# A change to a kernel

A Trainium2 kernel in raw Bass. Each change is traced through the code before it is run; then its result is given, and at the end why.

## The inputs

From the reference program:

~~~python
kernel_name = 'mk_flamingo_gated_d4_seqx_r4_48f84c'
~~~

The reference program's inputs, by name, type and shape:

~~~text
x: float32 [8, 256, 512]
fside_S2_0: float32 [256]
ctx_2048: float32 [8, 256, 512]
mask_SxS2_bc0: bool [256, 256]
mask_BxS2_bk0: bool [8, 256]
g_xattn: float32 [4]
g_ffn: float32 [4]
L0_xattn_k: float32 [32, 512]
L0_ffn_W_up: float32 [2048, 512]
L0_ffn_W_gate: float32 [2048, 512]
L0_ffn_W_down: float32 [512, 2048]
L1_xattn_w: float32 [512]
L1_xattn_u: float32 [512]
L1_ffn_weight: float32 [512, 512]
L1_ffn_scale_weight: float32 [512]
L1_ffn_bias: float32 [512]
L2_xattn_Wq: float32 [512, 512]
L2_xattn_bq: float32 [512]
L2_xattn_Wk: float32 [128, 512]
L2_xattn_bk: float32 [128]
L2_xattn_Wv: float32 [128, 512]
L2_xattn_bv: float32 [128]
L2_xattn_Wo: float32 [512, 512]
L2_xattn_bo: float32 [512]
L2_ffn_W_syn: float32 [2048, 512]
L2_ffn_b_syn: float32 [2048]
L2_ffn_W_out: float32 [512, 2048]
L2_ffn_b_out: float32 [512]
L2_ffn_gamma: float32 [512]
L2_ffn_beta: float32 [512]
L3_xattn_wq: float32 [512, 2048]
L3_xattn_wk: float32 [512, 512]
L3_xattn_wv: float32 [512, 512]
L3_xattn_wo: float32 [2048, 512]
L3_xattn_wk_ctx: float32 [512, 512]
L3_xattn_wv_ctx: float32 [512, 512]
L3_xattn_q_norm_w: float32 [128]
L3_xattn_k_norm_w: float32 [128]
L3_ffn_up_weight: float32 [2048, 512]
L3_ffn_down_weight: float32 [512, 2048]
L3_ffn_up_scale: float32 [2048]
L3_ffn_down_scale: float32 [512]
L3_ffn_output_scale: float32 [1]
~~~

## The kernel

This version passes the check below. Parts that the changes do not touch are left out, as marked.

~~~python
import math
from contextlib import ExitStack
import numpy as np
import concourse.bass as bass
from concourse import mybir
F32 = mybir.dt.float32
F16 = mybir.dt.float16
BF16 = mybir.dt.bfloat16
U8 = mybir.dt.uint8
ALU = mybir.AluOpType
ACT = mybir.ActivationFunctionType
AX = mybir.AxisListType
P = 128
B, S, D = 8, 256, 512
TT = S // P
KD = D // P
E = 2048
KE = E // P
NTILES = B * TT
PAIRS = B // 2
HC, HW = 32, 8
CH = 1024
LN_SCALE = 2048.0
NORM = 32768.0
LN_EPS = 1e-5
NEG = -1e30
class Chain:
    def __init__(self, eng, sem):
        self.eng, self.sem, self.total, self.at = eng, sem, 0, None
    def step(self, ins):
        self.total += 1
        ins.then_inc(self.sem, 1)
        return ins
    def settle(self):
        value = self.total if self.at is None else self.at + (self.total - self.start)
        self.eng.wait_ge(self.sem, value)
    def link(self, ins):
        self.step(ins)
        self.settle()
    def enter(self, i, per, trips, first=0):
        self.start, self.per, self.trips = self.total, per, trips
        self.at = i * per + (self.start - first * per)
    def leave(self):
        assert self.total - self.start == self.per, (self.total - self.start, self.per)
        self.total = self.start + self.per * self.trips
        self.at = None
def build(nc, t):
    ctx = ExitStack()
    with ctx:
        def sb(name, shape, dt=F32):
            return ctx.enter_context(nc.sbuf_tensor(name, shape, dt))
        def sem(name):
            return ctx.enter_context(nc.semaphore(name))
        X = sb("x_stream", [P, NTILES, D])
        area_a = sb("area_a", [P, 12288])
        area_b = sb("area_b", [P, 12288])
        area_c = sb("area_c", [P, 8192])
        area_g = sb("area_g", [P, 5120])
        xn = sb("xn", [P, 2, TT, D])
        xTh = sb("xT_high", [P, 2, KD, S], F16)
        xTl = sb("xT_low", [P, 2, KD, S], F16)
        stage = sb("stage", [P, 2, CH])
        ident = sb("ident", [P, P])
        identb = sb("ident_bf", [P, P], BF16)
        ones = sb("ones", [P, P])
        stats = sb("stats", [P, TT, 6])
        mv = sb("mean_var", [P, TT, 2])
        rstd = sb("rstd", [P, TT])
        half_pow = sb("half_pow", [P, 16])
        eps_col = sb("eps_col", [P, TT])
# ... lines 71 to 76 stand in the diff
            v = area[:, byte // 4:(byte + n + 3) // 4]
            if dt != F32:
                v = v.bitcast(dt)
            if len(shape) == 2:
                v = v.rearrange("p (a b) -> p a b", a=shape[0])
            if len(shape) == 3:
                v = v.rearrange("p (a b c) -> p a b c", a=shape[0], b=shape[1])
            return v
        names = {}
        def S1(name):
            k = names.setdefault(name, len(names))
            return sc[:, k:k + 1]
        sems = {}
        def sig(name):
            if name not in sems:
                sems[name] = sem(name)
            return sems[name]
        def at(i, par, per, k):
            if i is None:
                return k
            return i * (2 * per) + (par * per + k)
        block = ctx.enter_context(nc.Block())
        vT = view(area_b, 0, [KD * B, S]).rearrange("p (k b) s -> p k b s", k=KD)
        cT = view(area_c, 0, [KD * B, S]).rearrange("p (k b) s -> p k b s", k=KD)
        kv = view(area_b, 32768, [2, KD, 512])
        ctx_nat = view(area_g, 0, [2, TT, D])
        toep = view(area_g, 8192, [2, 512])
        skip_prod = view(area_g, 12288, [TT, D])
        conv_tmp = view(area_g, 16384, [2, 512])
        skip_mat = view(area_a, 0, [TT, P])
        block_mask = view(area_a, 1024, [P])
        skip_col = view(area_a, 1536, [TT])
        def fcount(i, par, sub, n, k):
            if i is None:
                return (8 * sub + par) * n + k
            return i * (2 * n) + ((8 * sub + par) * n + k)
        def front_norm(dve, chain, i, par, sub, xi, buf):
            for t_ in range(TT):
                chain.step(nc.vector.bn_stats(stats[:, t_, :], X[:, xi * TT + t_, :]))
            chain.settle()
            dve.sem_inc(sig("stats_seen"), 1)
            for t_ in range(TT):
                nc.vector.bn_aggr(mv[:, t_, :], stats[:, t_, :]).then_inc(sig("front_stats"), 1)
            dve.wait_ge(sig("front_rstd"), fcount(i, par, sub, 1, 1))
            for t_ in range(TT):
                nc.vector.tensor_scalar(xn[:, buf, t_, :], X[:, xi * TT + t_, :], mv[:, t_, 0:1], rstd[:, t_:t_ + 1],
                                        ALU.subtract, ALU.mult).then_inc(sig("xn_ready"), 1)
        def front_rstd(pool, pchain, i, par, sub):
            pool.wait_ge(sig("front_stats"), fcount(i, par, sub, TT, TT))
            pchain.link(nc.gpsimd.tensor_tensor(rstd[:, :], mv[:, :, 1], eps_col[:, :], ALU.add))
            nc.gpsimd.tensor_tensor(rstd[:, :], rstd[:, :], half_pow[:, 0:TT], ALU.pow).then_inc(sig("front_rstd"), 1)
        def front_transpose(pe, i, par, sub, buf):
            for t_ in range(TT):
                pe.wait_ge(sig("xn_ready"), fcount(i, par, sub, TT, t_ + 1))
                pe.wait_ge(sig("front_bank_free"), fcount(i, par, sub, TT, t_ + 1))
                for k in range(KD):
                    last = nc.tensor.transpose(psum[:, 0, k * P:(k + 1) * P], xn[:, buf, t_, k * P:(k + 1) * P], ident[:, :])
                last.then_inc(sig("xT_ready"), 1)
        def front_high(act, i, par, sub, buf):
            for t_ in range(TT):
                act.wait_ge(sig("xT_ready"), fcount(i, par, sub, TT, t_ + 1))
                nc.scalar.activation(xTh[:, buf, :, t_ * P:(t_ + 1) * P], psum[:, 0, :].rearrange("p (k n) -> p k n", k=KD),
                                     ACT.Copy, scale=LN_SCALE).then_inc(sig("xT_high_ready"), 1)
        def front_low(dve, i, par, sub, buf):
            for t_ in range(TT):
                dve.wait_ge(sig("xT_high_ready"), fcount(i, par, sub - 1, TT, t_ + 1))
                nc.vector.scalar_tensor_tensor(out=xTl[:, buf, :, t_ * P:(t_ + 1) * P],
                                               in0=psum[:, 0, :].rearrange("p (k n) -> p k n", k=KD), scalar=LN_SCALE,
                                               in1=xTh[:, buf, :, t_ * P:(t_ + 1) * P], op0=ALU.mult,
                                               op1=ALU.subtract).then_inc(sig("front_bank_free"), 1)
        def front_done(pe, i, par, sub):
            pe.wait_ge(sig("front_bank_free"), fcount(i, par, sub, TT, TT + 1))
        def following(i, par):
            return i * 2 + 1 if par == 0 else ((i + 1) & 3) * 2
        plan = []
        PREP_NO = {1: 1, 3: 2, 5: 3, 6: 4}
        NORM_NO = {3: 1, 6: 2}
        def add_prep(sub, mats):
            steps = []
            m0 = len(names)
            for k, m in enumerate(mats):
                if m[2] != "sign":
                    for c in range(m[1]):
                        steps.append((len(plan) + len(steps), 1, k, c))
            n1 = len(steps)
            for k, m in enumerate(mats):
                for c in range(m[1]):
# ... lines 164 to 180 stand in the diff
                if pas == 2 and kind == "split" and not scaled:
                    act.wait_ge(sig("prep_scalars"), NORM_NO[sub])
                    scaled = True
                act.wait_ge(sig(f"stage_loaded{j % 2}"), 16 * (j // 2 + 1))
                if pas == 1:
                    nc.scalar.activation(stage[:, j % 2, :], stage[:, j % 2, :], ACT.Abs if kind == "ternary" else ACT.Square,
                                         accum_out=part[:, col:col + 1]).then_inc(sig("stage_free"), 1)
                    col += 1
                elif kind == "split":
                    nc.scalar.activation(mats[k][3][:, c * CH:(c + 1) * CH], stage[:, j % 2, :], ACT.Copy,
                                         scale=S1(f"s_{mats[k][0]}")).then_inc(sig("prep_high"), 1)
                else:
                    nc.scalar.activation(mats[k][3][:, c * CH:(c + 1) * CH], stage[:, j % 2, :], ACT.Sign).then_inc(sig("stage_free"), 1)
        def prep_dve(dve, chain, prep, sub, hi_count):
            mats, steps, n1 = prep
            if n1:
                dve.wait_ge(sig("stage_free"), steps[0][0] + n1)
                col = 0
                nm = 0
                for m in mats:
                    if m[2] != "sign":
                        chain.step(nc.vector.reduce_sum(sc[:, 80 + nm:81 + nm], part[:, col:col + m[1]], AX.X))
                        col += m[1]
                        nm += 1
                chain.settle()
                nc.vector.tensor_copy(part[:, 24:24 + nm], sc[:, 80:80 + nm]).then_inc(sig("prep_sums"), 1)
                dve.wait_ge(sig("prep_total"), PREP_NO[sub])
                chain.link(nc.vector.tensor_scalar(sc[:, 80:80 + nm], psum[:, 7, 0:nm], 1e-30, None, ALU.max))
                if mats[0][2] == "ternary":
                    for k, m in enumerate(mats):
                        n = P * CH * m[1]
                        chain.step(nc.vector.tensor_scalar(S1(f"mean_{m[0]}"), psum[:, 7, k:k + 1], 1.0 / n, None, ALU.mult))
                        chain.step(nc.vector.tensor_scalar(S1(f"up_{m[0]}"), psum[:, 7, k:k + 1], 0.5 / n, 0.5e-8, ALU.mult, ALU.add))
                        chain.step(nc.vector.tensor_scalar(S1(f"dn_{m[0]}"), psum[:, 7, k:k + 1], -0.5 / n, -0.5e-8, ALU.mult, ALU.add))
                    chain.settle()
                else:
                    nc.vector.tensor_copy(sc[:, 88:88 + nm], sc[:, 80:80 + nm]).then_inc(sig("prep_squares"), 1)
                    dve.wait_ge(sig("prep_roots"), NORM_NO[sub])
                    for k, m in enumerate(mats):
                        chain.step(nc.vector.tensor_scalar(S1(f"s_{m[0]}"), sc[:, 88 + k:89 + k], NORM, None, ALU.mult))
                        chain.step(nc.vector.scalar_tensor_tensor(out=S1(f"inv_{m[0]}"), in0=sc[:, 88 + k:89 + k], scalar=1.0 / NORM,
                                                                  in1=sc[:, 80 + k:81 + k], op0=ALU.mult, op1=ALU.mult))
                    chain.settle()
                    nc.vector.tensor_copy(part[:, 24:25], part[:, 24:25]).then_inc(sig("prep_scalars"), 1)
            for j, pas, k, c in steps:
                if pas == 1 or mats[k][2] == "sign":
                    continue
                m = mats[k]
                if m[2] == "ternary":
                    dve.wait_ge(sig(f"stage_loaded{j % 2}"), 16 * (j // 2 + 1))
                    chain.link(nc.vector.tensor_scalar(prep_tmp[:, j % 2, :], stage[:, j % 2, :], S1(f"dn_{m[0]}"), None, ALU.is_lt))
                    nc.vector.scalar_tensor_tensor(out=m[3][:, c * CH:(c + 1) * CH], in0=stage[:, j % 2, :],
                                                   scalar=S1(f"up_{m[0]}"), in1=prep_tmp[:, j % 2, :], op0=ALU.is_gt,
                                                   op1=ALU.subtract).then_inc(sig("stage_free"), 1)
                else:
                    hi_count[0] += 1
                    dve.wait_ge(sig("prep_high"), hi_count[0])
                    nc.vector.scalar_tensor_tensor(out=m[4][:, c * CH:(c + 1) * CH], in0=stage[:, j % 2, :],
                                                   scalar=S1(f"s_{m[0]}"), in1=m[3][:, c * CH:(c + 1) * CH], op0=ALU.mult,
                                                   op1=ALU.subtract).then_inc(sig("stage_free"), 1)
        def prep_pe(pe, sub, nm):
            pe.wait_ge(sig("prep_sums"), PREP_NO[sub])
            nc.tensor.matmul(psum[:, 7, 0:nm], ones[:, :], part[:, 24:24 + nm], start=True, stop=True).then_inc(sig("prep_total"), 1)
        def prep_pool(pool, sub, nm):
            pool.wait_ge(sig("prep_squares"), NORM_NO[sub])
            nc.gpsimd.tensor_tensor(sc[:, 88:88 + nm], sc[:, 88:88 + nm], half_pow[:, 0:nm], ALU.pow).then_inc(sig("prep_roots"), 1)
        prep_tmp = view(area_g, 16384, [2, CH], F16)
        def flat(area, byte, n):
            return view(area, byte, [n], F16)
        prep1 = add_prep(1, [("w0_up", 8, "ternary", flat(area_a, 0, 8192), None),
# ... lines 251 to 267 left out
        def sp_stage0(sp):
            xd = t["x"].rearrange("(n p) d -> p n d", p=P)
            for c in range(4):
                sp.dma_start(X[:, c * 4:(c + 1) * 4, :], xd[:, c * 4:(c + 1) * 4, :]).then_inc(sig("x_loaded"), 16)
# ... lines 272 to 305 left out
        def dve_stage0(dve, dc):
# ... lines 307 to 314 left out
            with dve.Fori(0, PAIRS) as i:
                dc.enter(i, 8, PAIRS)
                for par in range(2):
# ... lines 318 to 322 left out
                    for t_ in range(TT):
                        dve.wait_ge(sig("skip_ps_ready"), at(i, par, TT, t_ + 1 + TT))
                        dc.link(nc.vector.tensor_tensor(conv_tmp[:, t_, :], psum[:, 2 + t_, :], ctx_nat[:, par, t_, :], ALU.mult))
                        xt = X[:, (i * 2 + par) * TT + t_, :]
# ... lines 327 to 330 left out
            with dve.Fori(0, HC // 2) as i:
                dc.enter(i, 6, HC // 2)
                for par in range(2):
                    for m in range(KD):
                        cols = bass.ds((i * 2 + par) * HW, HW)
                        tmp = conv_tmp[:, m % 2, :]
                        dve.wait_ge(sig("y_ready"), at(i, par, KD, m + 1))
                        nc.vector.tensor_tensor(
                            tmp.rearrange("p (b i j) -> p b i j", b=B, i=HW),
                            psum[:, 4 * par + m, :].rearrange("p (b i j) -> p b i j", b=B, i=HW),
                            cT[:, m, :, cols].unsqueeze(3).broadcast_to([P, B, HW, HW]), ALU.mult).then_inc(sig("y_drained"), 1)
                        dve.wait_ge(sig("y_drained"), at(i, par, KD, m + 1 + 2 * KD))
                        r = nc.vector.reduce_sum(vT[:, m, :, cols], tmp.rearrange("p (b i j) -> p b j i", b=B, i=HW), AX.X)
                        if m == KD - 1:
                            r.then_inc(sig("conv_reduced"), 1)
                        else:
                            dc.step(r)
                dc.leave()
            for n in range(NTILES):
                dve.wait_ge(sig("conv_T"), n + 1)
                nc.vector.scalar_tensor_tensor(out=X[:, n, :], in0=psum[:, 2 + n % 4, :], scalar=gates[:, 0:1], in1=X[:, n, :],
                                               op0=ALU.mult, op1=ALU.add).then_inc(sig("conv_added"), 1)
            dve.wait_ge(sig("conv_added"), NTILES)
        def pe_stage0(pe):
            pe.wait_ge(sig("tables_ready"), 1)
            with pe.Fori(0, PAIRS) as i:
                for par in range(2):
                    front_transpose(pe, i, par, 0, par)
                    for t_ in range(TT):
                        pe.wait_ge(sig("skip_prod_ready"), at(i, par, TT, t_ + 1))
                        pe.wait_ge(sig("skip_added"), at(i, par, TT, t_ + 1 + TT))
                        nc.tensor.matmul(psum[:, 2 + t_, :], skip_mat[:, t_, :], skip_prod[:, t_, :], start=True,
                                         stop=True).then_inc(sig("skip_ps_ready"), 1)
            pe.wait_ge(sig("skip_added"), 2 * TT + TT * B)
            with pe.Fori(0, HC // 2) as i:
                for par in range(2):
                    pe.wait_ge(sig(f"toep_loaded{par}"), i * 16 + 16)
                    for m in range(KD):
                        pe.wait_ge(sig("kv_ready"), at(i, par, KD, m + 1))
                        pe.wait_ge(sig("y_drained"), at(i, par, KD, m + 1))
                        for k in range(m + 1):
                            last = nc.tensor.matmul(psum[:, 4 * par + m, :], toep[:, par, (m - k) * P:(m - k + 1) * P],
                                                    kv[:, par, k, :], start=(k == 0), stop=(k == m))
                        last.then_inc(sig("y_ready"), 1)
                    pe.wait_ge(sig("y_ready"), at(i, par, KD, KD))
                    pe.sem_inc(sig("kv_used"), 1)
            pe.wait_ge(sig("conv_reduced"), HC)
            for n in range(NTILES):
                if n >= 4:
                    pe.wait_ge(sig("conv_added"), n - 3)
                for k in range(KD):
                    last = nc.tensor.transpose(psum[:, 2 + n % 4, k * P:(k + 1) * P],
                                               vT[:, k, n // TT, (n % TT) * P:(n % TT + 1) * P], ident[:, :])
                last.then_inc(sig("conv_T"), 1)
        def act_stage0(act):
            act.wait_ge(sig("constants_loaded"), 64)
            nc.scalar.activation(gates[:, :], gates[:, :], ACT.Tanh).then_inc(sig("gates_ready"), 1)
# ... lines 388 to 397 stand in the diff
            front_rstd(pool, pc, None, 0, 1)
            with pool.Fori(0, PAIRS) as i:
                pc.enter(i, 2, PAIRS)
                for par in range(2):
                    front_rstd(pool, pc, i, par + 1, 1)
                pc.leave()
        def pe_stage1(pe):
            prep_pe(pe, 1, 3)
            pe.wait_ge(sig("weights_ready"), 1)
            front_transpose(pe, None, 0, 1, 0)
            def down(i, par, j):
                for t_ in range(TT):
                    if j == 0:
                        pe.wait_ge(sig("ffn0_added"), at(i, par, TT, t_ + 1))
                    if t_ == 0:
                        pe.wait_ge(sig("hid_low_ready"), at(i, par, NJ, j + 1))
                    for k in (2 * j, 2 * j + 1):
                        for n, h in enumerate((hTh, hTl)):
                            last = nc.tensor.matmul(psum[:, 6 + t_, :], h[:, k, t_ * P:(t_ + 1) * P], w0_down[:, k, :],
                                                    start=(k == 0 and n == 0), stop=(k == KE - 1 and n == 1))
                    if j == NJ - 1:
                        last.then_inc(sig("down_ready"), 1)
            with pe.Fori(0, PAIRS) as i:
                for par in range(2):
                    front_done(pe, i, par, 1)
                    for j in range(NJ):
                        pe.wait_ge(sig("hid_ready"), at(i, par, NJ, j + 1))
                        for side, w in ((0, w0_up), (1, w0_gate)):
                            bank = 2 + 2 * (j % 2) + side
                            for m in (2 * j, 2 * j + 1):
                                out = psum[:, bank, (m % 2) * S:(m % 2 + 1) * S]
                                for k in range(KD):
                                    for n, xt in enumerate((xTh, xTl)):
                                        last = nc.tensor.matmul(out, w[:, k, m * P:(m + 1) * P], xt[:, par, k, :],
                                                                start=(k == 0 and n == 0), stop=(k == KD - 1 and n == 1))
                            last.then_inc(sig("up_gate_ready"), 1)
                        if j >= 2:
                            down(i, par, j - 2)
                        if j == 4:
                            front_transpose(pe, i, par + 1, 1, 1 - par)
# ... lines 438 to 444 stand in the diff
                for par in range(2):
                    for j in range(NJ):
                        act.wait_ge(sig("up_gate_ready"), at(i, par, 2 * NJ, 2 * j + 1))
                        nc.scalar.activation(th[:, j % 2, :], psum[:, 2 + 2 * (j % 2), :], ACT.Tanh,
                                             scale=S1("half_up")).then_inc(sig("tanh_ready"), 1)
                        if j == 4:
                            front_high(act, i, par + 1, 1, 1 - par)
                        act.wait_ge(sig("hid_ready"), at(i, par, NJ, j + 3))
                        nc.scalar.activation(hTh[:, 2 * j:2 * j + 2, :], hid[:, j % 2, :].rearrange("p (m s) -> p m s", m=2),
                                             ACT.Copy, scale=2.0 ** -26).then_inc(sig("hid_high_ready"), 1)
        def dve_stage1(dve, dc):
            prep_dve(dve, dc, prep1, 1, None)
            dc.step(nc.vector.tensor_scalar(S1("half_up"), S1("mean_w0_up"), 1e-8, 0.5 / LN_SCALE, ALU.add, ALU.mult))
            dc.link(nc.vector.tensor_scalar(S1("ffn0"), S1("mean_w0_up"), 1e-8, 8.0, ALU.add, ALU.mult))
            dc.step(nc.vector.tensor_scalar(part[:, 30:31], S1("mean_w0_gate"), 1e-8, S1("ffn0"), ALU.add, ALU.mult))
            dc.settle()
            dc.link(nc.vector.tensor_scalar(part[:, 31:32], S1("mean_w0_down"), 1e-8, part[:, 30:31], ALU.add, ALU.mult))
            dc.link(nc.vector.tensor_tensor(S1("ffn0"), part[:, 31:32], gates[:, 4:5], ALU.mult))
            dve.wait_ge(sig("stage_free"), len(prep1[1]))
            nc.vector.tensor_copy(part[:, 30:31], S1("ffn0")).then_inc(sig("weights_ready"), 1)
            front_norm(dve, dc, None, 0, 1, 0, 0)
            front_low(dve, None, 0, 1, 0)
            with dve.Fori(0, PAIRS) as i:
                dc.enter(i, 20, PAIRS)
                for par in range(2):
                    front_norm(dve, dc, i, par + 1, 1, following(i, par), 1 - par)
                    for j in range(NJ):
                        dve.wait_ge(sig("tanh_ready"), at(i, par, NJ, j + 1))
                        dve.wait_ge(sig("up_gate_ready"), at(i, par, 2 * NJ, 2 * j + 2))
                        dc.link(nc.vector.scalar_tensor_tensor(out=act_a[:, j % 2, :], in0=th[:, j % 2, :], scalar=1.0,
                                                               in1=psum[:, 2 + 2 * (j % 2), :], op0=ALU.add, op1=ALU.mult))
                        nc.vector.tensor_tensor(hid[:, j % 2, :], act_a[:, j % 2, :], psum[:, 3 + 2 * (j % 2), :],
                                                ALU.mult).then_inc(sig("hid_ready"), 1)
                        if j == 4:
                            front_low(dve, i, par + 1, 1, 1 - par)
                        dve.wait_ge(sig("hid_high_ready"), at(i, par, NJ, j + 1))
                        nc.vector.scalar_tensor_tensor(out=hTl[:, 2 * j:2 * j + 2, :],
                                                       in0=hid[:, j % 2, :].rearrange("p (m s) -> p m s", m=2),
                                                       scalar=2.0 ** -26, in1=hTh[:, 2 * j:2 * j + 2, :], op0=ALU.mult,
                                                       op1=ALU.subtract).then_inc(sig("hid_low_ready"), 1)
                    for t_ in range(TT):
                        xt = X[:, (i * 2 + par) * TT + t_, :]
                        dve.wait_ge(sig("down_ready"), at(i, par, TT, t_ + 1))
                        nc.vector.scalar_tensor_tensor(out=xt, in0=psum[:, 6 + t_, :], scalar=S1("ffn0"), in1=xt,
                                                       op0=ALU.mult, op1=ALU.add).then_inc(sig("ffn0_added"), 1)
                dc.leave()
        wkv_w = S1("w_0"); [S1(f"w_{k}") for k in range(1, KD)]
        wkv_u = S1("u_0"); [S1(f"u_{k}") for k in range(1, KD)]
# ... lines 493 to 549 left out
        def dve_stage2(dve, dc):
# ... lines 551 to 555 left out
            with dve.Fori(0, PAIRS) as i:
                dc.enter(i, 38, PAIRS)
                for par in range(2):
# ... lines 559 to 585 left out
                    dc.link(nc.vector.tensor_tensor(wk_no, wk_d[:, 0], wk_p[:, :, 0:S], ALU.mult))
                    dc.link(nc.vector.tensor_tensor(wk_t3, wk_t3, wk_d[:, 1], ALU.add))
                    dc.step(nc.vector.reciprocal(wk_t3, wk_t3))
                    dve.wait_ge(sig("wkv_ev_ready"), at(i, par, 1, 1))
                    dc.link(nc.vector.tensor_tensor(wk_no, wk_no, wk_t2, ALU.add))
                    nc.vector.tensor_tensor(wk_y, wk_no, wk_t3, ALU.mult).then_inc(sig("wkv_y_ready"), 1)
                    for t_ in range(TT):
                        xt = X[:, (i * 2 + par) * TT + t_, :]
# ... lines 594 to 625 left out
                sp.dma_start(raw34[:, offs34[name]:offs34[name] + n], t[name]).then_inc(sig("raw34_loaded"), 16)
            sp.dma_start(view(area_c, 20480, [2048]), t["w2_o"]).then_inc(sig("raw34_loaded"), 16)
            sp.dma_start(mask_u8[64:P], t["mask_q"]).then_inc(sig("mask4_loaded"), 16)
            sp.sem_inc(sig("ffn1_added"), TT)
        def pool_stage3(pool, pc):
            pool.wait_ge(sig("mask4_loaded"), 16)
            for s in range(4):
                for c in range(2):
                    nc.gpsimd.tensor_scalar(KM4[64:P, s, c], mask_u8[64:P, 2 * (s % 2) + c, :].unsqueeze(1).broadcast_to([64, G2, S]),
                                            -BIG, None, ALU.mult).then_inc(sig("mask4_built"), 1)
            pool.wait_ge(sig("mask4_built"), 8)
            prep_pool(pool, 3, 4)
            with pool.Fori(0, PAIRS) as i:
                pc.enter(i, 2, PAIRS)
                for par in range(2):
                    front_rstd(pool, pc, i, par + 1, 3)
                pc.leave()
        def act_stage3(act):
            act.wait_ge(sig("raw34_scaled"), 1)
            for m, (name, n) in enumerate(PARTS34):
                o = offs34[name]
                nc.scalar.activation(square_junk[:, 0:n], raw34[:, o:o + n], ACT.Square,
                                     accum_out=part[:, m:m + 1]).then_inc(sig("square34_ready"), 1)
                act.wait_ge(sig("square34_ready"), m + 1)
            act.wait_ge(sig("prep_scalars"), NORM_NO[3])
            for name, n in PARTS34:
                o = offs34[name]
                nc.scalar.activation(w34h[:, o:o + n], raw34[:, o:o + n], ACT.Copy, scale=S1(f"s_{name}")).then_inc(sig("high34_ready"), 1)
            with act.Fori(0, PAIRS) as i:
                for par in range(2):
                    front_high(act, i, par + 1, 3, 1 - par)
        def norms(dve, dc, sub, mats, source, col):
            nm = len(mats)
            nc.vector.tensor_copy(part[:, 24:24 + nm], source).then_inc(sig("prep_sums"), 1)
            dve.wait_ge(sig("prep_total"), PREP_NO[sub])
            dc.link(nc.vector.tensor_scalar(sc[:, 80:80 + nm], psum[:, 7, 0:nm], 1e-30, None, ALU.max))
            nc.vector.tensor_copy(sc[:, 88:88 + nm], sc[:, 80:80 + nm]).then_inc(sig("prep_squares"), 1)
            dve.wait_ge(sig("prep_roots"), NORM_NO[sub])
            for k, m in enumerate(mats):
                dc.step(nc.vector.tensor_scalar(S1(f"s_{m}"), sc[:, 88 + k:89 + k], NORM, None, ALU.mult))
                dc.step(nc.vector.scalar_tensor_tensor(out=S1(f"inv_{m}"), in0=sc[:, 88 + k:89 + k], scalar=1.0 / NORM,
                                                       in1=sc[:, 80 + k:81 + k], op0=ALU.mult, op1=ALU.mult))
            dc.settle()
        def dve_stage3(dve, dc):
            dve.wait_ge(sig("raw34_loaded"), 16 * 6)
            w = raw34[:, 0:KD * D].rearrange("p (k n) -> p k n", k=KD)
            dc.step(nc.vector.tensor_tensor(w, w, w1_scale.unsqueeze(1).broadcast_to([P, KD, D]), ALU.mult))
            dc.settle()
# ... lines 674 to 680 stand in the diff
            for m, (name, n) in enumerate(PARTS34):
                o = offs34[name]
                dve.wait_ge(sig("high34_ready"), m + 1)
                nc.vector.scalar_tensor_tensor(out=w34l[:, o:o + n], in0=raw34[:, o:o + n], scalar=S1(f"s_{name}"),
                                               in1=w34h[:, o:o + n], op0=ALU.mult, op1=ALU.subtract).then_inc(sig("low34_ready"), 1)
            dve.wait_ge(sig("low34_ready"), 3)
            with dve.Fori(0, PAIRS) as i:
                dc.enter(i, 8, PAIRS)
                for par in range(2):
                    front_norm(dve, dc, i, par + 1, 3, following(i, par), 1 - par)
                    front_low(dve, i, par + 1, 3, 1 - par)
                    for t_ in range(TT):
                        xt = X[:, (i * 2 + par) * TT + t_, :]
                        dve.wait_ge(sig("ffn1_ready"), at(i, par, TT, t_ + 1))
                        nc.vector.scalar_tensor_tensor(out=xt, in0=psum[:, 2 + t_, :], scalar=S1("ffn1"), in1=xt,
                                                       op0=ALU.mult, op1=ALU.add).then_inc(sig("ffn1_added"), 1)
                    for t_ in range(TT):
                        xt = X[:, (i * 2 + par) * TT + t_, :]
                        dve.wait_ge(sig("ffn1_added"), at(i, par, TT, t_ + 1 + TT))
                        dc.step(nc.vector.tensor_tensor(xt, xt, ffn1_bias, ALU.add))
                dc.leave()
            dc.settle()
        def product3(out, a, b, first, last_):
            combos = ((a[0], b[0]), (a[0], b[1]), (a[1], b[0]))
            for n, (u, v) in enumerate(combos):
                r = nc.tensor.matmul(out, u, v, start=(first and n == 0), stop=(last_ and n == 2))
            return r
        def pe_stage3(pe):
            prep_pe(pe, 3, 4)
            pe.wait_ge(sig("low34_ready"), 3)
            wh, wl = w34("w1", D)
            with pe.Fori(0, PAIRS) as i:
                for par in range(2):
                    front_done(pe, i, par, 3)
                    for t_ in range(TT):
                        pe.wait_ge(sig("ffn1_added"), at(i, par, TT, t_ + 1))
                        rows = slice(t_ * P, (t_ + 1) * P)
                        for k in range(KD):
                            last = product3(psum[:, 2 + t_, :], (xTh[:, par, k, rows], xTl[:, par, k, rows]),
                                            (wh[:, k, :], wl[:, k, :]), k == 0, k == KD - 1)
                        last.then_inc(sig("ffn1_ready"), 1)
                    front_transpose(pe, i, par + 1, 3, 1 - par)
        H2, G2, HD2 = 32, 8, 16
        ST = 4 * HD2
        BIG = 60000.0
        QS, KS, MS = 2.0 ** 7, 2.0 ** 14, 2.0 ** -6
        HALF = H2 // 2
        SLOT_MAX, SLOT_PAD = 3 * HD2, 3 * HD2 + 1
# ... lines 729 to 753 left out
        pT4 += [stage[:, n, :].rearrange("p (k n) -> p k n", k=TT) for n in range(2)]
# ... lines 755 to 807 left out
        def pool_stage4(pool, pc):
# ... lines 809 to 811 left out
            def bias(i, st):
                pool.wait_ge(sig("x4_added"), nth(i, st, 1, 1))
                xt = X[:, i * 4 + st, :]
# ... lines 815 to 1026 left out
        def act_stage4(act):
# ... lines 1028 to 1074 left out
            for n, (b_, w) in enumerate(((b2_q, D), (b2_kv, 2 * P))):
                nc.scalar.activation(square_junk4[:, 0:w], b_, ACT.Square, accum_out=part[:, 8 + n:9 + n]).then_inc(sig("bound_sums_ready"), 1)
# ... lines 1077 to 1138 left out
        def dve_stage4(dve, dc):
# ... lines 1140 to 1176 left out
            def x_stats(i, par, xi):
                for t_ in range(TT):
                    dc.step(nc.vector.bn_stats(stats[:, t_, :], X[:, xi * TT + t_, :]))
# ... lines 1180 to 1183 left out
            def x_scale(i, par, xi):
                dve.wait_ge(sig("front_rstd"), fcount(i, par, 4, 1, 1))
                for t_ in range(TT):
                    nc.vector.tensor_scalar(xn[:, par % 2, t_, :], X[:, xi * TT + t_, :], mv[:, t_, 0:1], rstd[:, t_:t_ + 1],
# ... lines 1188 to 1194 left out
            def maxima(i, st, u):
                dve.wait_ge(sig("s4_ready"), nth(i, st, G2, u + 1))
                src = psum[:, 2:4, :].rearrange("p a (h k) -> p (a h) k", h=2)
                nc.vector.tensor_reduce(max4[:, st % 2, 4 * u:4 * u + 4], src, AX.X, ALU.max, negate=True).then_inc(sig("max4_ready"), 1)
            def o_norm(i, st, hf):
# ... lines 1200 to 1202 left out
                dc.link(nc.vector.reciprocal(rsum4, src[:, :, :, HD2]))
                nc.vector.tensor_tensor(o_nat[:, hf * 256:(hf + 1) * 256].rearrange("p (g h d) -> p h g d", g=4, h=4), src[:, :, :, 0:HD2],
                                        rsum4.unsqueeze(3).broadcast_to([P, 4, 4, HD2]), ALU.mult).then_inc(sig("o4_nat_ready"), 1)
            def x_add(i, st):
                xt = X[:, i * 4 + st, :]
# ... lines 1208 to 1233 left out
            dc.link(nc.vector.tensor_scalar(part[:, 14:16], part[:, 14:16], 1.0, None, ALU.max))
            dc.step(nc.vector.scalar_tensor_tensor(out=S1("exp4"), in0=part[:, 14:15], scalar=HD2 ** -0.5 / (QS * KS), in1=part[:, 15:16],
                                                   op0=ALU.mult, op1=ALU.mult))
            dc.link(nc.vector.reciprocal(part[:, 12:14], part[:, 14:16]))
# ... lines 1238 to 1342 left out
        def sp_stage5(sp):
# ... lines 1344 to 1346 left out
            prep_load(sp, prep5)
            sp.sem_inc(sig("z5_ready"), 4)
            sp.sem_inc(sig("y5_drained"), 1)
        def pool_stage5(pool, pc):
            pool.wait_ge(sig("bound_squares_ready"), 2)
            nc.gpsimd.tensor_tensor(part[:, 29:30], part[:, 28:29], half_pow[:, 0:1], ALU.pow).then_inc(sig("bound_roots_ready"), 1)
            with pool.Fori(0, PAIRS) as i:
                pc.enter(i, 6, PAIRS)
                for par in range(2):
                    front_rstd(pool, pc, i, par + 1, 5)
                    for t_ in range(TT):
                        pool.wait_ge(sig("stats5_ready"), at(i, par, TT, t_ + 1))
                        pc.link(nc.gpsimd.tensor_tensor(rstd5, mv5[:, 1:2], eps_col[:, 0:1], ALU.add))
# ... lines 1360 to 1364 left out
        def pe_stage5(pe):
            prep_pe(pe, 5, 2)
            pe.wait_ge(sig("weights_ready"), 2)
            with pe.Fori(0, PAIRS) as i:
                for par in range(2):
                    front_done(pe, i, par, 5)
                    for t_ in range(TT):
                        for n in range(4):
                            if n == 0 or t_ == 1:
                                pe.wait_ge(sig("z5_ready") if t_ else sig("h5_low_ready5"), at(i, par, 4 * TT, 4 + n + 1) if t_ else at(i, par, 4 * TT, 1))
                            for k in range(KD):
                                for m, xt in enumerate((xTh, xTl)):
# ... lines 1377 to 1390 left out
                    for t_ in range(TT):
                        pe.wait_ge(sig("y5_drained"), at(i, par, TT, t_ + 1))
                        for n in range(4):
                            pe.wait_ge(sig("h5_low_ready5"), at(i, par, 4 * TT, 4 * t_ + n + 2))
                            for k in range(4 * n, 4 * n + 4):
                                for m, h in enumerate((h5h[t_], h5l[t_])):
# ... lines 1397 to 1399 left out
        def act_stage5(act):
            act.wait_ge(sig("tables_loaded"), 128)
            act.wait_ge(sig("weights5_tables"), 1)
            nc.scalar.activation(z5[:, 0, :], b5_syn, ACT.Square, accum_out=part[:, 27:28]).then_inc(sig("bound_sums_ready"), 1)
            prep_act(act, prep5, 5, None)
            with act.Fori(0, PAIRS) as i:
                for par in range(2):
                    for k in range(HALVINGS):
                        act.wait_ge(sig("cand5_ready"), at(i, par, HALVINGS, k + 1))
                        nc.scalar.activation(junk5[:, 1, :], z5[:, 1, :], ACT.Sign, bias=cand5[:, 1:2], scale=-1.0,
                                             accum_out=count5[:, 1:2]).then_inc(sig("count5_ready"), 1)
# ... lines 1411 to 1416 left out
        def dve_stage5(dve, dc):
# ... lines 1418 to 1432 left out
            dc.link(nc.vector.scalar_tensor_tensor(out=part[:, 31:32], in0=S1("mean_w2_syn"), scalar=float(D), in1=part[:, 30:31],
                                                   op0=ALU.mult, op1=ALU.add))
            dc.link(nc.vector.tensor_scalar(part[:, 31:32], part[:, 31:32], 1.0 / NORM, 1e-30, ALU.mult, ALU.max))
# ... lines 1436 to 1438 left out
            dve.wait_ge(sig("stage_free"), len(plan5))
            nc.vector.tensor_copy(part[:, 30:31], S1("k5")).then_inc(sig("weights_ready"), 1)
            nc.vector.tensor_copy(part[:, 29:30], S1("k5")).then_inc(sig("h5_low_ready5"), 1)
            with dve.Fori(0, PAIRS) as i:
                dc.enter(i, 294, PAIRS)
                for par in range(2):
# ... lines 1445 to 1452 left out
                    dc.link(nc.vector.reduce_max(max5, z5, AX.X))
# ... lines 1454 to 1458 left out
                    for k in range(HALVINGS):
                        dve.wait_ge(sig("cand5_ready"), at(i, par, HALVINGS, k + 1))
                        dc.step(nc.vector.tensor_scalar(junk5[:, 0, :], z5[:, 0, :], cand5[:, 0:1], 0.0, ALU.is_ge, ALU.add,
                                                        accum_out=count5[:, 0:1]))
# ... lines 1463 to 1489 left out
                    for t_ in range(TT):
# ... lines 1491 to 1494 left out
                        dc.link(nc.vector.tensor_tensor(y5, y5, b5_out, ALU.add))
                        dc.link(nc.vector.bn_stats(stats5, y5))
# ... lines 1497 to 1499 left out
                        dc.link(nc.vector.tensor_scalar(y5, y5, mv5[:, 0:1], rstd5, ALU.subtract, ALU.mult))
                        dc.link(nc.vector.tensor_tensor(y5, y5, gamma5, ALU.mult))
                        dc.link(nc.vector.tensor_tensor(y5, y5, beta5, ALU.add))
                        xt = X[:, (i * 2 + par) * TT + t_, :]
                        dc.link(nc.vector.tensor_tensor(xt, xt, y5, ALU.add))
# ... lines 1505 to 1525 left out
        cb6 = stage[:, 0, :].rearrange("p (k s) -> p k s", k=KD)
        ch6 = stage[:, 1, 0:512].bitcast(F16).rearrange("p (k s) -> p k s", k=KD)
        cl6 = stage[:, 1, 512:1024].bitcast(F16).rearrange("p (k s) -> p k s", k=KD)
        small6 = sb("small6", [P, 96])
# ... lines 1530 to 1532 left out
        key_w6 = sb("key_w6", [P, P])
        norm_w6 = view(area_b, 16384, [2, P])
        tri6 = sb("tri6", [P, P], BF16)
# ... lines 1536 to 1538 left out
        def sp_stage6(sp):
            sp.wait_ge(sig("stage_done"), 2)
            prep_load(sp, prep6)
# ... lines 1542 to 1660 left out
        def act_stage6(act):
            prep_act(act, prep6, 6, None)
            act.wait_ge(sig("weights_ready"), 3)
            with act.Fori(0, PAIRS) as i:
                for par in range(2):
# ... lines 1666 to 1684 left out
                    for t_ in range(TT):
# ... lines 1686 to 1695 left out
                        for h in range(H3):
# ... lines 1697 to 1701 left out
                            nc.scalar.activation(p6[:, h % 2, 0:nk], psum[:, 2 + h % 2, 0:nk], ACT.Exp, bias=nmax6[:, h % 2:h % 2 + 1],
                                                 scale=-1.0, accum_out=sum6[:, h:h + 1]).then_inc(sig("p6_ready"), 1)
# ... lines 1704 to 1707 left out
        def dve_stage6(dve, dc):
# ... lines 1709 to 1723 left out
            dve.wait_ge(sig("stage_free"), prep6[1][-1][0] + 1)
            dc.settle()
            nc.vector.tensor_copy(part[:, 30:31], S1("q6")).then_inc(sig("weights_ready"), 1)
            def rotate(i, par, r, n, wq, t_, extra):
                m = n + extra
                dve.wait_ge(sig("n6_ready"), at(i, par, NR6, r + 1))
                dc.link(nc.vector.reduce_sum(squares6[:, 0:m], r6[:, 0:m, :], AX.X))
# ... lines 1731 to 1737 left out
                dc.link(nc.vector.tensor_tensor(r6[:, 0:n, :], r6[:, 0:n, :], turn6[:, 0:n, :], ALU.add))
# ... lines 1739 to 1741 left out
            with dve.Fori(0, PAIRS) as i:
                dc.enter(i, PER6, PAIRS)
                for par in range(2):
# ... lines 1745 to 1751 left out
                    for t_ in range(TT):
                        rotate(i, par, TT + t_, H3, 0, t_, 0)
                        nk = NK6[t_]
                        for h in range(H3 + 1):
                            if h < H3:
                                u = t_ * H3 + h
                                dve.wait_ge(sig("s6_ready"), at(i, par, TT * H3, u + 1))
                                nc.vector.tensor_reduce(nmax6[:, h % 2:h % 2 + 1], psum[:, 2 + h % 2, 0:nk], AX.X,
                                                        ALU.min).then_inc(sig("nmax6_ready"), 1)
                            if h >= 1:
# ... lines 1762 to 1765 left out
                                if v % 4 == 3:
                                    q = v // 4
                                    dve.wait_ge(sig("p6_ready"), at(i, par, TT * H3, u + 1))
                                    dc.link(nc.vector.reciprocal(rsum6[:, 4 * q:4 * q + 4], sum6[:, 4 * q:4 * q + 4]))
# ... lines 1770 to 1773 left out
                        xt = X[:, (i * 2 + par) * TT + t_, :]
# ... lines 1775 to 1792 left out
        def sp_stage7(sp):
# ... lines 1794 to 1797 left out
            prep_load(sp, prep7)
            sp.sem_inc(sig("hid7_ready"), 2 * 2)
            sp.sem_inc(sig("y7_drained"), TT)
            with sp.Fori(0, PAIRS) as i:
                for par in range(2):
                    sp.wait_ge(sig("x7_ready"), at(i, par, TT, TT))
                    xo = t["out"].rearrange("(b t p) d -> p b t d", p=P, t=TT)
                    sp.dma_start(xo[:, i * 2 + par], X[:, bass.ds((i * 2 + par) * TT, TT), :]).then_inc(sig("stored"), 16)
# ... lines 1806 to 1814 left out
        def pe_stage7(pe):
# ... lines 1816 to 1818 left out
            def down(i, par, j):
                for t_ in range(TT):
# ... lines 1821 to 1824 left out
                    for k in (2 * j, 2 * j + 1):
                        for n, h in enumerate((hTh7, hTl7)):
# ... lines 1827 to 1830 left out
            with pe.Fori(0, PAIRS) as i:
                for par in range(2):
                    front_done(pe, i, par, 7)
                    for j in range(NJ):
                        pe.wait_ge(sig("hid7_ready"), at(i, par, 2 * NJ, 2 * j + 2))
                        for m in (2 * j, 2 * j + 1):
                            out = psum[:, 2 + j % 2, (m % 2) * S:(m % 2 + 1) * S]
                            for k in range(KD):
                                for n, xt in enumerate((xTh, xTl)):
# ... lines 1840 to 1848 left out
        def act_stage7(act):
            act.wait_ge(sig("tables_loaded"), 272)
            nc.scalar.activation(part[:, 0:KE], up_scale, ACT.Square, accum_out=part[:, 24:25]).then_inc(sig("bound_sums_ready"), 1)
            prep_act(act, prep7, 7, None)
# ... lines 1853 to 1867 left out
        def dve_stage7(dve, dc):
# ... lines 1869 to 1876 left out
            dc.link(nc.vector.tensor_tensor(part[:, 30:31], part[:, 30:31], gates[:, 7:8], ALU.mult))
            dc.link(nc.vector.tensor_tensor(S1("y7"), part[:, 30:31], out_scale, ALU.mult))
            dc.link(nc.vector.tensor_scalar(down_scale, down_scale, S1("y7"), None, ALU.mult))
            dve.wait_ge(sig("stage_free"), prep7[1][-1][0] + 1)
            nc.vector.tensor_copy(part[:, 30:31], S1("y7")).then_inc(sig("weights_ready"), 1)
            with dve.Fori(0, PAIRS) as i:
                dc.enter(i, 4, PAIRS)
                for par in range(2):
# ... lines 1885 to 1895 left out
                    for t_ in range(TT):
                        xt = X[:, (i * 2 + par) * TT + t_, :]
# ... lines 1898 to 1910 left out
        def _(pool):
            pc = Chain(pool, sig("pool_steps"))
            pc.link(nc.gpsimd.memset(half_pow[:, :], -0.5))
            pc.link(nc.gpsimd.memset(eps_col[:, :], LN_EPS))
# ... lines 1915 to 1985 left out
~~~

## The check

Each version is built for the chip and then run in the instruction-level simulator with its race detector on. The run must end, and the outputs must be finite and agree with the reference within bounds. A version can fail by a data race, a semaphore race, a deadlock, NaN or inf, wrong values, a read of memory that it has not written, or a refusal by the build. The simulator fills memory that was never written with NaN and refuses most reads of bytes that still belong to an earlier tile.

## Change 1, to the kernel above

~~~diff
--- before.py
+++ after.py
@@ -71,6 +71,7 @@
         gates = sb("gates", [P, 8])
         sc = sb("scalars", [P, 96])
         part = sb("partial_sums", [P, 32])
+        ctx_sums = sb("ctx_sums", [P, KD])
         psum = ctx.enter_context(nc.psum_tensor("psum", [P, 8, 512], F32))
         def view(area, byte, shape, dt=F32):
             n = int(np.prod(shape)) * (4 if dt == F32 else 1 if dt == U8 else 2)
@@ -164,17 +165,30 @@
                     steps.append((len(plan) + len(steps), 2, k, c))
             plan.extend(steps)
             return mats, steps, n1
-        def prep_load(sp, prep):
+        def prep_load(sp, prep, first=0):
             mats, steps, n1 = prep
-            for j, pas, k, c in steps:
+            for j, pas, k, c in steps[first:]:
                 if j >= 2:
                     sp.wait_ge(sig("stage_free"), j - 1)
                 sp.dma_start(stage[:, j % 2, :], t[mats[k][0]][:, c * CH:(c + 1) * CH]).then_inc(sig(f"stage_loaded{j % 2}"), 16)
-        def prep_act(act, prep, sub, hi_count):
+        def prep_sums(act, prep):
+            mats, steps, n1 = prep
+            def load(j, k, c):
+                if j >= 2:
+                    act.wait_ge(sig("stage_free"), j - 1)
+                act.dma_start(stage[:, j % 2, :], t[mats[k][0]][:, c * CH:(c + 1) * CH]).then_inc(sig(f"stage_loaded{j % 2}"), 16)
+            for col, (j, pas, k, c) in enumerate(steps[:n1]):
+                if col == 0:
+                    load(j, k, c)
+                if col + 1 < n1:
+                    load(*steps[col + 1][:1], *steps[col + 1][2:])
+                act.wait_ge(sig(f"stage_loaded{j % 2}"), 16 * (j // 2 + 1))
+                nc.scalar.activation(stage[:, j % 2, :], stage[:, j % 2, :], ACT.Abs, accum_out=part[:, col:col + 1]).then_inc(sig("stage_free"), 1)
+        def prep_act(act, prep, sub, hi_count, first=0):
             mats, steps, n1 = prep
             col = 0
             scaled = False
-            for j, pas, k, c in steps:
+            for j, pas, k, c in steps[first:]:
                 kind = mats[k][2]
                 if pas == 2 and kind == "ternary":
                     continue
@@ -388,10 +402,11 @@
             act.wait_ge(sig("ctxT_loaded"), 16 * KD)
             for k in range(KD):
                 nc.scalar.activation(view(area_a, 8192 + 8192 * k, [2048]), cT[:, k].rearrange("p b s -> p (b s)"), ACT.Square,
-                                     accum_out=part[:, 16 + k:17 + k]).then_inc(sig("ctx_squares_ready"), 1)
+                                     accum_out=ctx_sums[:, k:k + 1]).then_inc(sig("ctx_squares_ready"), 1)
+            prep_sums(act, prep1)
         NJ = KE // 2
         def sp_stage1(sp):
-            prep_load(sp, prep1)
+            prep_load(sp, prep1, prep1[2])
             sp.sem_inc(sig("hid_ready"), 2)
             sp.sem_inc(sig("ffn0_added"), TT)
         def pool_stage1(pool, pc):
@@ -438,7 +453,7 @@
                     down(i, par, NJ - 2)
                     down(i, par, NJ - 1)
         def act_stage1(act):
-            prep_act(act, prep1, 1, None)
+            prep_act(act, prep1, 1, None, prep1[2])
             front_high(act, None, 0, 1, 0)
             act.wait_ge(sig("weights_ready"), 1)
             with act.Fori(0, PAIRS) as i:
@@ -674,7 +689,7 @@
             nc.vector.tensor_scalar(ffn1_bias, ffn1_bias, gates[:, 5:6], None, ALU.mult).then_inc(sig("raw34_scaled"), 1)
             dve.wait_ge(sig("square34_ready"), 3)
             dve.wait_ge(sig("ctx_squares_ready"), KD)
-            dc.link(nc.vector.reduce_sum(part[:, 3:4], part[:, 16:16 + KD], AX.X))
+            dc.link(nc.vector.reduce_sum(part[:, 3:4], ctx_sums[:, :], AX.X))
             norms(dve, dc, 3, [m for m, _ in PARTS34] + ["ctx"], part[:, 0:4], 0)
             nc.vector.scalar_tensor_tensor(out=S1("ffn1"), in0=S1("inv_w1"), scalar=1.0 / LN_SCALE, in1=gates[:, 5:6],
                                            op0=ALU.mult, op1=ALU.mult).then_inc(sig("prep_scalars"), 1)
~~~

### Trace

1. The diff in order.
 - New tile `ctx_sums`, [P, KD] F32, 16 bytes per partition.
 - `prep_load` gains `first`, slicing `steps[first:]`. It touches `stage`, `stage_free` and `stage_loaded0/1`.
 - New `prep_sums(act, prep)`: ACT issues the pass-1 loads itself and runs Abs with `accum_out=part[:, col:col + 1]`.
 - `prep_act` gains `first`.
 - `act_stage0`: the context squares accumulate into `ctx_sums`; `prep_sums(act, prep1)` is then called.
 - `sp_stage1` and `act_stage1` pass `prep1[2]` as `first`.
 - `dve_stage3`: `reduce_sum` reads `ctx_sums[:, :]` instead of `part[:, 16:16 + KD]`.

2. Step numbering. `plan = []` precedes `prep1 = add_prep(1, ...)`, so j starts at 0. `w0_up` has 8 chunks, and `prep_pe(pe, 1, 3)` implies three matrices. The other two entries are left out, but each holds 512 x 2048 = 1048576 elements, or 8 chunks of P*CH = 131072. So n1 = 24: pass 1 is j = 0..23 and pass 2 is j = 24..47. A step tuple is (j, pas, k, c), so `load(*steps[col + 1][:1], *steps[col + 1][2:])` passes j, k, c as `load` expects. `prep1` is bound before any stage function runs, and the function name `prep_sums` does not collide with the string in `sig("prep_sums")`.

3. Can ACT stall on its own waits?
 - col 0: load 0 and load 1 go out with no wait; ACT then waits `stage_loaded0` >= 16, and Abs raises `stage_free` to 1.
 - col 1: load 2 waits `stage_free` >= 1, already owed by Abs 0. ACT then waits `stage_loaded1` >= 16.
 - col 12: load 13 waits `stage_free` >= 12 (Abs 0..11 issued earlier); then `stage_loaded0` >= 16*7 = 112, the seventh even load.
 - col 23: 24 < 24 is false, so there is no load; ACT waits `stage_loaded1` >= 192, the twelfth odd load, and `stage_free` reaches 24.
 Every wait has its producer earlier on the same queue or in a DMA already issued, so the loop ends.

4. Is a stage slot overwritten while in use? Load j writes slot j % 2, last used by Abs j-2. The wait for j-1 completions covers Abs 0..j-2, because `then_inc` is on the activation and the Trainium skill says ScalarE is strict FIFO with engine-attached increments firing on completion. For load 13 that means Abs 11 on slot 1 has finished. The in-place write of Abs is covered by the same increment.

5. Can two DMAs fill one semaphore wait between them? The Trainium skill warns that two DMAs in flight on one semaphore can pass a wait early. `stage_loaded0` gets load j+2 only after Abs j completed, and Abs j itself waited for the full count of load j. So each parity has one load in flight. At the handover SP's first step is j = 24, with `sp.wait_ge(sig("stage_free"), j - 1)` = 23: Abs 22 is done, hence load 22 landed at 192. Step 25 waits for 24, hence Abs 23 and load 23. ACT issues no load beyond 23, so the two queues never overlap on a parity.

6. Who else raises `stage_free` meanwhile? In `prep_dve` the first wait is `steps[0][0] + n1` = 24, and only afterwards come the ternary increments. ACT's largest wait in `prep_sums` is j-1 = 22. The increments 1..24 are all ACT's, so no count is ambiguous. DVE's pass-2 waits start at `stage_loaded0` >= 16*13 = 208, which only SP's load 24 can complete. SP's wait of 25 for j = 26 is met by DVE's first pass-2 increment. The shift of issuer leaves no gap.

7. `prep_act(act, prep1, 1, None, 24)` in `act_stage1`: every remaining step has pas = 2, and for `ternary` the loop continues. `prep_dve` tests `mats[0][2] == "ternary"` and makes mean, up and dn scalars for all matrices, and `dve_stage1` reads `mean_w0_gate` and `mean_w0_down`. So nothing is issued there, nothing is summed twice, and Abs is the right function for all three.

8. Does moving the sums earlier hit other users of `stage` or `part`? The printed stage-0 views lie in `area_a`, `area_b`, `area_c` and `area_g`; `stage` is its own tensor, and its later aliases (`pT4`, `cb6`) belong to stages 4 and 6. `part` columns 0..23 are read by `prep_dve` after `stage_free` reaches 24. The printed stage-0 code has no other `part` access; some stage-0 lines are left out and cannot be checked. ACT's junk squares write `area_a`, while pass 1 writes only `stage` and `part`. `act_stage0` is printed whole, and no front work of other engines waits there on ACT's squares or on `prep_sums`, so longer ACT work in stage 0 blocks none of it.

9. `ctx_sums`: four ACT squares write columns 0..3, one each, every one with `ctx_squares_ready`. DVE waits `ctx_squares_ready` >= KD = 4 before reading [P, 4]; all bytes are written under that name. Columns 16..19 of `part` are also pass-1 targets (16..23), so the former read gave weight sums in place of context squares. Does the corrected sum change values badly? `s_ctx` = 32768 / norm and `inv_ctx` = norm / 32768 remain reciprocal to each other. No element exceeds the norm, so a scaled half value stays at or below 32768, inside float16 range. The result should not change badly.

10. Space. The printed tiles: X 32768, areas 49152 + 49152 + 32768 + 20480, xn 8192, xTh and xTl 8192, stage 8192 come to 208896. ident, identb and ones add 1280; stats through part add 688; small6, key_w6 and tri6 add 1152: 212016. With `ctx_sums` that is 212032 against about 208 KiB (about 212,800), leaving about 800. Further allocations may stand in lines left out, so the total cannot be formed; growth is 16 bytes, a small remaining risk.

11. Legality: ACT may issue DMAs (HWDGE per the Trainium skill); the loads are plain F32 DRAM to SBUF copies without cast, and `accum_out` is F32 SBUF as before.

12. Weighing: no fault followed from the printed lines. The riskiest new access is SP's load 24 into slot 0 behind ACT's load 22, and it is closed by `sp.wait_ge(sig("stage_free"), j - 1)` at 23. Residual doubt lies in the SBUF limit and unprinted stage-0 lines. The forecast is a pass.

Verdict before the run: it passes the check (chance of passing: 83 in 100).

### Result

The version passed the check. It also gave the right result on a Trainium2 chip.

## Why change 1 passed

A near version failed with a data race:

~~~text
RaceCondition: Single-core race (core 0)
WRITE(area_a) without proper synchronization with prior op WRITE(area_a) which is Activation instruction #50, but this WRITE is only synchronized with Activation instructions through #49.
Prior Instruction I-1262 : ACT Activation out=[dt.float32@area_a_set+2048:[[12288, 128], [1, 2048]], dt.float32@ctx_sums_set:[[4, 128], [1, 1]]] in=[dt.float32@area_c_set:[[8192, 128], [1, 2048]], 0, 1, 0] func=ActivationFunctionType.Square  update:S[ctx_squares_ready]++1
[cut]
~~~

From that version to this one:

~~~diff
--- before.py
+++ after.py
@@ -401,8 +401,8 @@
             nc.scalar.activation(gates[:, :], gates[:, :], ACT.Tanh).then_inc(sig("gates_ready"), 1)
             act.wait_ge(sig("ctxT_loaded"), 16 * KD)
-            prep_sums(act, prep1)
             for k in range(KD):
                 nc.scalar.activation(view(area_a, 8192 + 8192 * k, [2048]), cT[:, k].rearrange("p b s -> p (b s)"), ACT.Square,
                                      accum_out=ctx_sums[:, k:k + 1]).then_inc(sig("ctx_squares_ready"), 1)
+            prep_sums(act, prep1)
         NJ = KE // 2
         def sp_stage1(sp):
~~~

The dangerous bytes are in `area_a`. The context squares write junk to `view(area_a, 8192 + 8192 * k, [2048])`, while `w0_up` lives in `flat(area_a, 0, 8192)`, that is bytes 0 to 16383. The square for k = 0 covers bytes 8192 to 16383, the upper half of those weights. DVE fills them in pass 2 through `out=m[3][:, c * CH:(c + 1) * CH]`, from c = 4 on inside the overlap.

The only wait on ACT that the printed `prep_dve` makes before these writes is `dve.wait_ge(sig("stage_free"), steps[0][0] + n1)`, that is 24. Here `prep_sums(act, prep1)` stands after the squares. The 24th increment comes from a later Abs on the same queue, and the Trainium skill calls ScalarE strict FIFO with increments on completion, so the squares are finished. Before the change, `prep_act` in `act_stage1` gave the same order.

The near version issued `prep_sums` first. The message names the k = 0 square (`area_a_set+2048`) as Activation #50, and a later write synchronized only through #49, likely the last Abs. The second writer is cut; DVE's ternary weight write is likely. `ctx_squares_ready` cannot help: the printed wait on it is in `dve_stage3`.

The trace in hindsight. The forecast was right, but the place that breaks in the near version was not closed. Step 8 came nearest: "ACT's junk squares write `area_a`, while pass 1 writes only `stage` and `part`" is true, yet it stops before DVE's pass-2 writes to `w0_up` in `area_a`. Step 12 named load 24 as the riskiest access instead. The counts 23, 24, 112, 192, 208 and 212032 recount as written. Steps 2, 8 and 10 rested partly on left-out lines: the other two matrices, stage-0 lines and further allocations. The result settles the space doubt and shows no race or wrong value from the unprinted stage-0 lines.

To carry over. When a change moves the increments that another engine waits for, list every earlier compute instruction on that queue that writes a buffer the waiting engine reads or overwrites, or reads one that it overwrites, and check that it still stands before the last compute increment awaited.
